# A change to a kernel

A Trainium2 kernel in raw Bass. Each change is traced through the code before it is run; then its result is given, and at the end why.

## The inputs

From the reference program:

~~~python
kernel_name = 'mk_flamingo_gated_d2_seqx_r8_9a86ac'
~~~

The reference program's inputs, by name, type and shape:

~~~text
x: float32 [4, 256, 256]
ctx_512: float32 [4, 256, 64]
g_xattn: float32 [2]
g_ffn: float32 [2]
L0_xattn_W0: float32 [8, 64, 32]
L0_xattn_a_self0: float32 [8, 32]
L0_xattn_a_neigh0: float32 [8, 32]
L0_xattn_b0: float32 [8, 32]
L0_xattn_W1: float32 [8, 256, 32]
L0_xattn_a_self1: float32 [8, 32]
L0_xattn_a_neigh1: float32 [8, 32]
L0_xattn_b1: float32 [8, 32]
L0_ffn_gate_w: float32 [704, 256]
L0_ffn_up_w: float32 [704, 256]
L0_ffn_down_w: float32 [256, 704]
L0_ffn_gate_s: float32 [704]
L0_ffn_up_s: float32 [704]
L0_ffn_down_s: float32 [256]
L1_xattn_Wq: float32 [64, 64]
L1_xattn_Wk: float32 [64, 64]
L1_xattn_gamma_raw: float32 []
L1_ffn_gate_w: float32 [8, 256]
L1_ffn_w1: float32 [8, 512, 256]
L1_ffn_w2: float32 [8, 256, 512]
L1_ffn_w3: float32 [8, 512, 256]
~~~

## The kernel

This version passes the check below. Parts that the changes do not touch are left out, as marked.

~~~python
from contextlib import ExitStack
import concourse.bass as bass
from concourse import mybir
F32, I32, U32, BF16 = mybir.dt.float32, mybir.dt.int32, mybir.dt.uint32, mybir.dt.bfloat16
ALU = mybir.AluOpType
ACT = mybir.ActivationFunctionType
AX = mybir.AxisListType
P = 128
B, N, C = 4, 256, 256
T = B * N // P
D = 64
H, FO = 8, 32
WX = H * FO + 2 * H
INTER = 704
IT = -(-INTER // P)
# ... lines 16 to 21 stand in the diff
PAIRS_MIN, PAIRS_MAX = SLOTS // P // 2, (NB - 1) // 2
PAD = 4096
HT = T // 2
# ... lines 25 to 28 left out
def rows(ap):
# ... lines 30 to 33 left out
    return flat.rearrange("(a n) -> a n", a=1).to_broadcast([P, n])
def build(nc, x_in, ctx_in, ctxT_in, g_xattn, g_ffn, gamma, w0_in, w0T_in, b0_in, w1_in, w1T_in, a_in, b1_in,
          gw_in, uw_in, dw_in, gs_in, us_in, ds_in, wq_in, wk_in, rg_in, e1_in, e3_in, e2_in,
          out, force_general=False):
    xn3_dram = nc.dram_tensor("xn3_rows", [B * N, C], F32, kind="Internal").ap()
    ctx = ExitStack()
    with ctx:
        def sb(name, shape, dt=F32):
            return ctx.enter_context(nc.sbuf_tensor(name, shape, dt))
        def sem(name):
            return ctx.enter_context(nc.semaphore(name))
        PS = ctx.enter_context(nc.psum_tensor("PS", [P, 8, 512], F32))
        ident = sb("ident", [P, P])
        ones = sb("ones", [P, P])
        before = sb("before", [P, P])
# ... lines 49 to 79 left out
        at = (7 * 1024, 3 * 1024)
        mask = [e1[:, a:a + 1024].rearrange("p (t c) -> p t c", t=HT) for a in (7 * 1024, 4 * 1024)]
        hot = [e3[:, a:a + 1024].rearrange("p (t c) -> p t c", t=HT) for a in at]
        hotT = [e2[:, a:a + 1024].rearrange("p (b m c) -> p b m c", b=2, m=2) for a in at]
# ... lines 84 to 94 left out
        hT = sb("hT", [P, IT, HN])
        w0T = wbuf[:, 0, 0:2 * D].rearrange("p (k n) -> p k n", k=2)
        avec = wbuf[:, 0, 2 * D:2 * D + 4 * 2 * H].rearrange("p (l k n) -> p l k n", l=2, k=2)
        w1T = wbuf[:, 1, :].rearrange("p (k n) -> p k n", k=2)
        z = [zb, zc]
# ... lines 100 to 106 stand in the diff
        veps = sb("veps", [P, HT])
        rstd = sb("rstd", [P, HT])
        top = sb("top", [P, HT, 8])
        lead = sb("lead", [P, 2, HT])
# ... lines 111 to 117 stand in the diff
        gEa = h0T[0][:, 0, :].rearrange("p (a n) -> p a n", a=2)
        gEb = h0T[0][:, 1, :].rearrange("p (a n) -> p a n", a=2)
        gnm = sb("gnm", [P, 2])
# ... lines 121 to 135 left out
        nb = sb("nb", [P, E, E])
        nblk = sb("nblk", [P, E])
        incl = sb("incl", [P, E])
# ... lines 139 to 144 stand in the diff
        run = sb("run", [P, E, T])
        same_e = sb("same_e", [P, E, T])
        slf = sb("slf", [P, 2 * T])
        sli = sb("sli", [P, 2 * T], I32)
        sji = sb("sji", [P, 2 * T], I32)
        spi = sb("spi", [P, 2 * T], I32)
# ... lines 151 to 176 left out
        consts = sem("consts")
# ... lines 178 to 184 left out
        qk_done = sem("qk_done")
        qk_copied = sem("qk_copied")
# ... lines 187 to 192 stand in the diff
        wa_done = sem("wa_done")
        wa_copied = sem("wa_copied")
# ... lines 195 to 217 left out
        xnT_copied = sem("xnT_copied")
# ... lines 219 to 250 left out
        hhT_copied = sem("hhT_copied")
        y_done = sem("y_done")
# ... lines 253 to 275 stand in the diff
        order = lambda names: {stage: n for n, stage in enumerate(s for s in SCHEDULE if s[0] in names)}
        LN = order(("pick", "norm_ffn", "attn_stats", "moe_stats"))
        XT = order(("turn_ffn", "turn_moe"))
# ... lines 279 to 281 left out
        def pairs_in_use(engine):
            engine.wait_ge(blocks_ready, 1)
            return engine.value_load(blocks[0:1, 1:2], min_val=PAIRS_MIN, max_val=PAIRS_MAX)
        block = ctx.enter_context(nc.Block())
        @block.sync
        def _(sp):
# ... lines 288 to 297 left out
            for w, src in ((gw, gw_in), (uw, uw_in)):
                sp.dma_start(w[:, :, :], src.rearrange("(k p) n -> p k n", p=P)).then_inc(ffn_loaded, 16)
            for v, src in ((gs, gs_in), (us, us_in)):
                sp.dma_start(v[:, :], src).then_inc(ffn_loaded, 16)
# ... lines 302 to 306 left out
            def load_expert(e):
                for w, src in ((e1, e1_in), (e3, e3_in), (e2, e2_in)):
                    sp.dma_start(w[:, e * 1024:(e + 1) * 1024], src[e]).then_inc(experts_loaded, 16)
# ... lines 310 to 314 left out
            for p, (t, n) in enumerate(PARTS):
# ... lines 316 to 322 left out
                sp.wait_ge(xn_ready, XT["turn_moe", p] + 1)
# ... lines 324 to 328 left out
        def _(pool):
            done = [0]
            def own(ins):
                done[0] += 1
                ins.then_inc(pool_done, 1)
                pool.wait_ge(pool_done, done[0])
            pool.memset(ones[:, :], 1.0).then_inc(consts, 1)
            pool.memset(nhalf[:, :], -0.5).then_inc(consts, 1)
            pool.memset(one8[:, :], 1.0).then_inc(consts, 1)
            own(pool.memset(ident[:, :], 0.0))
            pool.affine_select(out=ident[:, :], in_=ident[:, :], compare_op=ALU.not_equal, fill=1.0,
                               base=0, pattern=[[-1, P]], channel_multiplier=1).then_inc(consts, 1)
            own(pool.memset(before[:, :], 1.0))
            pool.affine_select(out=before[:, :], in_=before[:, :], compare_op=ALU.is_gt, fill=0.0,
                               base=0, pattern=[[1, P]], channel_multiplier=-1).then_inc(consts, 1)
            small = dict(allow_small_or_imprecise_dtypes=True)
            pool.iota(iota_p[:, :], [[1, P]], base=0, channel_multiplier=0, **small).then_inc(consts, 1)
            pool.iota(iota_e[:, :], [[1, E]], base=0, channel_multiplier=0, **small).then_inc(consts, 1)
            pool.iota(iota_q[:, :], [[P, E]], base=0, channel_multiplier=0, **small).then_inc(consts, 1)
            pool.iota(iota_b[:, :], [[1, NL]], base=0, channel_multiplier=0, **small).then_inc(consts, 1)
            own(pool.memset(same_e[:, :, :], 1.0))
            pool.memset(same_e[:, :, 0], 0.0).then_inc(consts, 1)
# ... lines 351 to 358 stand in the diff
                                   nhalf[:, 0:tiles], ALU.pow).then_inc(rstd_ready, 1)
            def gather(j, q):
                pool.tensor_copy(gidx[q][:, :], idsu[:, bass.ds(j, 1)]).then_inc(gidx_set, 1)
                pool.wait_ge(gidx_set, j + 1)
                pool.sem_inc(pool_passed)
                pool.indirect_dma_start(
                    out=xg[q], out_offset=None, in_=xn3_dram,
                    in_offset=bass.IndirectOffsetOnAxis(ap=gidx[q][:, 0:1], axis=0),
                    bounds_check=bound, oob_is_err=False).then_inc(gathered[q], 16)
            def scatter(j, q):
                pool.tensor_copy(sidx[q][:, :], idsu[:, bass.ds(j, 1)]).then_inc(sidx_set, 1)
# ... lines 370 to 372 left out
                pool.indirect_dma_start(
                    out=out, out_offset=bass.IndirectOffsetOnAxis(ap=sidx[q][:, 0:1], axis=0),
                    in_=yv[q], in_offset=None,
                    bounds_check=bound, oob_is_err=False, compute_op=ALU.add).then_inc(scattered[q], 16)
            bound = pool.to_reg(B * N - 1)
# ... lines 378 to 385 left out
            def pair(i, first=False):
# ... lines 387 to 407 left out
        def _(act):
# ... lines 409 to 420 left out
            def queries(h):
# ... lines 422 to 427 left out
            def sims(h):
                for q in range(4):
                    act.wait_ge(sim_done, q + 1)
                    act.activation(sim[:, 2 * q:2 * q + 2, :], PS[:, q, :].rearrange("p (a n) -> p a n", a=2),
                                   copy, scale=1.0 / 16.0).then_inc(sim_copied, 1)
            def logits(h):
                act.wait_ge(wa_done, 1)
                act.activation(w0x[:, H * FO:WX], PS[0:D, 0, 0:2 * H], copy)
                act.activation(w1x[:, :, H * FO:WX], PS[:, 0, 2 * H:6 * H].rearrange("p (k n) -> p k n", k=2),
                               copy).then_inc(wa_copied, 1)
# ... lines 438 to 445 stand in the diff
            def graph_hot(h):
                for b in range(2):
# ... lines 448 to 450 left out
            def graph_first(h):
                act.wait_ge(g0_done, h + 1)
                act.activation(g0T[h][:, :], PS[0:D, BANK[h], :], copy).then_inc(g0_copied, 1)
            def graph_hidden(h):
                act.wait_ge(gat_loaded, 16 * 4)
                act.wait_ge(h0_done, h + 1)
                for k in range(2):
                    ins = act.activation(z[h][:, k * HN:(k + 1) * HN], PS[:, BANK[h] + k, :], ACT.Exp, bias=b0[:, k:k + 1])
                ins.then_inc(h0_exp, 1)
            def graph_feat(h):
# ... lines 461 to 463 left out
            def graph_out(h):
                act.wait_ge(out1_done, h + 1)
                act.activation(z[h][:, :], PS[:, BANK[h]:BANK[h] + 2, :].rearrange("p b n -> p (b n)"), ACT.Exp).then_inc(out1_exp, 1)
            def general_path(h):
                sem_g = general[h]
                with act.Fori(0, 2) as b:
                    start = b * BATCH_STEPS + 1
                    for at in (PRE_STEPS, PRE_STEPS + H * HEAD_STEPS + MID_STEPS):
                        with act.Fori(0, H) as hd:
                            act.wait_ge(sem_g, start + hd * HEAD_STEPS + (at + 6))
                            act.activation(gEa[:, 0, :], gEb[:, 0, :], ACT.Exp, bias=gnm[:, 0:1],
                                           accum_out=gsum[:, 0:1])
                            act.activation(gEa[:, 1, :], gEb[:, 1, :], ACT.Exp, bias=gnm[:, 1:2],
                                           accum_out=gsum[:, 1:2]).then_inc(sem_g, 1)
                        act.wait_ge(sem_g, start + (at + H * HEAD_STEPS + 2))
                        act.activation(gEb[:, :, :], gEa[:, :, :], ACT.Exp).then_inc(sem_g, 1)
                act.wait_ge(sem_g, 1 + 2 * BATCH_STEPS)
            def graph_check(h):
                act.wait_ge(flag_ready, h + 1)
                r = act.value_load(flag[0:1, h:h + 1], min_val=0, max_val=1)
                with act.If(r):
                    general_path(h)
            def turn_ffn(h):
                act.wait_ge(xnT_done, XT["turn_ffn", h] + 1)
                act.activation(xnT[:, h, :, :], PS[:, 6:8, :], copy).then_inc(xnT_copied, 1)
            def turn_moe(p):
                t, n = PARTS[p]
                bank, at = TURN_BANK[p], (t % HT) * P
                act.wait_ge(xnT_done, XT["turn_moe", p] + 1)
                act.wait_ge(ffn_u_done, IT * (t // HT + 1))
                act.activation(xnT[:, t // HT, :, at:at + n * P], PS[:, bank:bank + 2, 0:n * P], copy)\
                   .then_inc(xnT_copied, 1)
            def ffn_up(h, it):
                n = h * IT + it
                M = min(P, INTER - it * P)
                act.wait_ge(ffn_g_done, n + 1)
                if n == 0:
                    act.wait_ge(scales_ready, 1)
                if n >= 2:
# ... lines 503 to 509 stand in the diff
                if name in steps:
                    steps[name](*at)
# ... lines 512 to 525 left out
            def scale_y(j, q):
                act.wait_ge(y_done, j + 1)
                act.wait_ge(coef_ready, 1)
                act.activation(yv[q], PS[:, 6 + q, 0:C], copy,
                               scale=coef[:, bass.ds(j, 1)]).then_inc(y_scaled, 1)
# ... lines 531 to 533 left out
            def pair(i, first=False):
# ... lines 535 to 554 left out
        def _(dve):
            done = [0]
            def own(ins):
                done[0] += 1
                ins.then_inc(dve_done, 1)
                dve.wait_ge(dve_done, done[0])
            def mark(ins):
                done[0] += 1
                ins.then_inc(dve_done, 1)
                return done[0]
            def after(n):
                dve.wait_ge(dve_done, n)
            def stats(src, tiles=HT, at=0):
                for i in range(tiles):
                    ins = dve.bn_stats(stat[:, at + i, :], src[:, i, :])
                own(ins)
                for i in range(tiles):
                    ins = dve.bn_aggr(mv[:, at + i, :], stat[:, at + i, :])
                own(ins)
                dve.tensor_scalar(veps[:, at:at + tiles], mv[:, at:at + tiles, 1], EPS, None, ALU.add)\
                   .then_inc(var_ready, 1)
# ... lines 576 to 624 stand in the diff
                dve.wait_ge(x_loaded[h], 16)
                stats(half(x, h))
                deviations(LN["pick", h])
                for i in range(HT):
                    ins = dve.tensor_scalar(mask[h][:, i, :], x[:, h * HT + i, :], mv[:, i, 0:1],
                                            rstd[:, i:i + 1], ALU.subtract, ALU.mult)
                own(ins)
                flat = mask[h].rearrange("p a b -> p (a b)")
                own(dve.tensor_scalar(flat, flat, 1.0, BIG, ALU.subtract, ALU.mult))
# ... lines 634 to 636 left out
                for i in range(HT):
                    ins = dve.tensor_scalar(hot[h][:, i, :], mask[h][:, i, :], top[:, i, 0:1], None, ALU.is_ge)
# ... lines 639 to 641 left out
                dve.tensor_tensor(lead[:, 1, :], top[:, :, 0], top[:, :, 1], ALU.subtract)
                own(dve.tensor_scalar(lead[:, 0, :], lead[:, 0, :], ULPS, LEAD, ALU.mult, ALU.add))
                own(dve.tensor_tensor(good[:, h, 0:HT], lead[:, 1, :], lead[:, 0, :], ALU.is_gt))
            def scales(h):
# ... lines 646 to 654 left out
            def hidden_elu(h):
                dve.wait_ge(h0_exp, h + 1)
                own(dve.tensor_scalar(z[h][:, :], z[h][:, :], 1.0, 1.0, ALU.min, ALU.subtract))
                for k in range(2):
                    ins = dve.scalar_tensor_tensor(out=h0T[h][:, k, :], in0=PS[:, BANK[h] + k, :],
                                                   scalar=b0[:, k:k + 1], in1=z[h][:, k * HN:(k + 1) * HN], op0=ALU.add, op1=ALU.max)
                ins.then_inc(h0_ready, 1)
            def graph_feat(h):
# ... lines 663 to 673 left out
                dve.tensor_scalar(gmin[:, h, 1:2], gmin[:, h, 0:1], -1.0, 1.0 if not force_general else 2.0,
                                  ALU.mult, ALU.add).then_inc(good_ready, 1)
            def graph_elu(h):
# ... lines 677 to 680 left out
            def add_graph(h):
                xh = half(xr, h).rearrange("p t c -> p (t c)")
                dve.scalar_tensor_tensor(out=xh, in0=z[h][:, :], scalar=tg[:, 0:1], in1=xh,
                                         op0=ALU.mult, op1=ALU.add).then_inc(graph_over, 1)
                dve.wait_ge(graph_over, h + 1)
            def general_path(h):
                g = general[h]
                dve.memset(gnm[:, :], 0.0).then_inc(g, 1)
                def step(at, ins):
                    ins.then_inc(g, 1)
                def heads(start, at, b):
                    with dve.Fori(0, H) as hd:
# ... lines 693 to 707 left out
                        dve.tensor_tensor(gEb[:, :, :].rearrange("p a b -> p (a b)"),
                                          gEb[:, :, :].rearrange("p a b -> p (a b)"),
                                          mask[h].rearrange("p a b -> p (a b)")[:, bass.ds(b * (2 * N), 2 * N)],
                                          ALU.add).then_inc(g, 1)
                        dve.wait_ge(g, k + 5)
                        dve.tensor_reduce(gnm[:, :], gEb[:, :, :], AX.X, ALU.max, negate=True).then_inc(g, 1)
# ... lines 714 to 722 left out
                with dve.Fori(0, 2) as b:
                    start = b * BATCH_STEPS + 1
                    dve.wait_ge(g, start)
                    dve.tensor_copy(gctxT[:, :], ctxT[:, bass.ds(b * N + h * HN, N)]).then_inc(g, 1)
# ... lines 727 to 736 left out
                    dve.tensor_scalar(gEa[:, :, :], gEb[:, :, :], -1.0, None, ALU.add).then_inc(g, 1)
                    dve.wait_ge(g, k + 4)
                    for m in range(2):
                        ins = dve.scalar_tensor_tensor(out=gout[:, m, :], in0=PS[:, 6, m * N:(m + 1) * N],
# ... lines 741 to 748 left out
                    dve.tensor_tensor(gout[:, :, :], gout[:, :, :], b1[:, :].unsqueeze(1).to_broadcast([P, 2, C]),
                                      ALU.add).then_inc(g, 1)
# ... lines 751 to 753 left out
                    dve.tensor_scalar(gEa[:, :, :], gEb[:, :, :], -1.0, None, ALU.add).then_inc(g, 1)
# ... lines 755 to 758 left out
            def graph_check(h):
                dve.wait_ge(bad_counted, h + 1)
                dve.tensor_scalar(flag[:, h:h + 1], PS[:, 3, 0:1], 1.0, None, ALU.min).then_inc(flag_ready, 1)
# ... lines 762 to 771 left out
            def norm_ffn(h):
# ... lines 773 to 777 left out
            def ffn_up(h, it):
# ... lines 779 to 786 left out
                dve.scalar_tensor_tensor(out=hT[0:M, it, :], in0=wbuf[0:M, n % 2, :], scalar=cgu[0:M, it:it + 1],
                                         in1=PS[0:M, 2 + n % 2, :], op0=ALU.mult, op1=ALU.mult)\
                   .then_inc(ffn_h_ready, 1)
            def ffn_down(p):
# ... lines 791 to 795 left out
                dve.tensor_tensor(y.rearrange("p (t c) -> p t c", t=n),
                                  PS[:, bank:bank + n // 2, :].rearrange("p b (t c) -> p (b t) c", t=2),
                                  dsr[:, :].unsqueeze(1).to_broadcast([P, n, C]), ALU.mult).then_inc(down_read, 1)
                dve.wait_ge(down_read, p + 1)
                own(dve.tensor_tensor(xp, xp, y, ALU.add))
            def attn_stats(p):
                t, n = PARTS[p]
# ... lines 803 to 810 stand in the diff
                dve.scalar_tensor_tensor(out=rs[:, 1, 0:n], in0=mv[:, cols, 0], scalar=-1.0, in1=rs[:, 0, 0:n],
                                         op0=ALU.mult, op1=ALU.mult)
                own(dve.tensor_scalar(rs[:, 2, 0:n], rs[:, 0, 0:n], 1.0, None, ALU.add))
                for i in range(n):
                    ins = dve.tensor_scalar(xr[:, t + i, :], xr[:, t + i, :], rs[:, 2, i:i + 1],
                                            rs[:, 1, i:i + 1], ALU.mult, ALU.add)
# ... lines 817 to 820 left out
                dve.scalar_tensor_tensor(out=xp, in0=PS[:, bank:bank + n // 2, :].rearrange("p b c -> p (b c)"),
                                         scalar=cc[:, 3:4], in1=xp, op0=ALU.mult, op1=ALU.add)\
# ... lines 823 to 827 left out
            def norm_moe(p):
                t, n = PARTS[p]
                if p == 0:
                    dve.wait_ge(xnT_done, XT["turn_ffn", 1] + 1)
                else:
                    dve.wait_ge(rows_stored, 16)
                    dve.wait_ge(xnT_done, XT["turn_moe", 0] + 1)
                deviations(LN["moe_stats", p])
                normalise(t, n).then_inc(xn_ready, 1)
            def choices(p):
# ... lines 838 to 843 left out
                    ins = dve.max(out=mx8[:, t, :], in_=sc[:, t, :])
                own(ins)
# ... lines 846 to 852 stand in the diff
            for stage in SCHEDULE:
                name, *at = stage
                if name in steps:
                    steps[name](*at)
                search(FILL.get(stage, 0))
            own(dve.tensor_copy(idxf[:, :, :], ix8[:, :, 0:2]))
            by_choice = lambda ap: ap.rearrange("p t k -> p k t").unsqueeze(3).to_broadcast([P, 2, T, E])
            flat4 = lambda a: a[:, :, :, :].rearrange("p k t e -> p (k t e)")
            both = lambda a: a.unsqueeze(1).to_broadcast([P, 2, T, E])
            for k in range(2):
                ins = dve.tensor_tensor(O[:, k], iota_e[:, :].unsqueeze(1).to_broadcast([P, T, E]),
                                        idxf[:, :, k].unsqueeze(2).to_broadcast([P, T, E]), ALU.is_equal)
            own(ins)
            dve.tensor_tensor(Os[:, :, :].rearrange("p e t -> p t e"), O[:, 0], O[:, 1], ALU.add)\
               .then_inc(onehots_ready, 1)
            for k in range(2):
                ins = dve.tensor_tensor(Dk[:, k], mx8[:, :, k].unsqueeze(2).to_broadcast([P, T, E]), sc[:, :, :],
                                        ALU.subtract)
# ... lines 871 to 890 left out
            for k in range(2):
                ins = dve.tensor_tensor(O[:, k], O[:, k], run[:, :, :].rearrange("p e t -> p t e"), ALU.mult)
# ... lines 893 to 901 left out
            for n in range(2):
                ins = dve.tensor_tensor(RH[:, 1 + n], RH[:, 0], token[:, n, :].unsqueeze(2).to_broadcast([P, 2 * T, NL]),
# ... lines 904 to 913 left out
            dve.tensor_tensor(idsu[:, :], lst[:, :], PS[:, 6, NL:2 * NL], ALU.add).then_inc(list_ready, 1)
# ... lines 915 to 917 left out
            dve.tensor_scalar(eoff[:, :], eblk[:, :], float(E - 1), 1024.0, ALU.min, ALU.mult).then_inc(eoff_ready, 1)
# ... lines 919 to 923 left out
            for k in range(2):
                ins = dve.tensor_tensor(Fk[:, k], mx8[:, :, k].unsqueeze(2).to_broadcast([P, T, E]), ab[:, :, :],
# ... lines 926 to 939 left out
            for n in range(3):
                ins = dve.tensor_tensor(RH[:, 3 + n], RH[:, 0], parts[:, n, :].unsqueeze(2).to_broadcast([P, 2 * T, NL]),
# ... lines 942 to 945 left out
            for n in range(1, 3):
                ins = dve.tensor_tensor(coef[:, :], coef[:, :], PS[:, 7, n * NL:(n + 1) * NL], ALU.add)
# ... lines 948 to 950 left out
            def gate(j, me):
                dve.wait_ge(silu_tanh, j + 1)
                dve.scalar_tensor_tensor(out=wbuf[:, me, :], in0=th[:, me, :], scalar=1.0, in1=PS[:, me, :],
                                         op0=ALU.add, op1=ALU.mult).then_inc(w_ready, 1)
# ... lines 955 to 958 left out
            def pair(i, first=False):
# ... lines 960 to 968 left out
        def _(pe):
            def queries(h):
# ... lines 971 to 975 left out
            def sims(h):
# ... lines 977 to 984 left out
            def logits(h):
                pe.wait_ge(logits_loaded, 48)
                pe.wait_ge(sim_copied, 2)
# ... lines 988 to 999 left out
            def graph_hot(h):
# ... lines 1001 to 1007 left out
            def graph_first(h):
# ... lines 1009 to 1015 left out
            def graph_hidden(h):
# ... lines 1017 to 1021 left out
            def graph_feat(h):
# ... lines 1023 to 1030 left out
            def graph_out(h):
# ... lines 1032 to 1085 left out
            def graph_check(h):
                pe.wait_ge(good_ready, h + 1)
                pe.wait_ge(sim_copied, 4)
                pe.matmul(PS[:, 3, 0:1], ones[:, :], gmin[:, h, 1:2], start=True, stop=True).then_inc(bad_counted, 1)
                if h == 1:
                    pe.wait_ge(xnT_copied, 1)
# ... lines 1092 to 1102 left out
            def turn_ffn(h):
# ... lines 1104 to 1106 left out
            def ffn_up(h, it):
                n = h * IT + it
                M = min(P, INTER - it * P)
                if n >= 2:
                    pe.wait_ge(ffn_h_ready, n - 1)
                if it == 0:
                    pe.wait_ge(xnT_copied, XT["turn_ffn", h] + 1)
                for w, bank, ready in ((gw, n % 2, ffn_g_done), (uw, 2 + n % 2, ffn_u_done)):
                    for k in range(2):
                        mm = pe.matmul(PS[0:M, bank, :], w[:, k, it * P:it * P + M], xnT[:, h, k, :],
                                       start=(k == 0), stop=(k == 1))
                    mm.then_inc(ready, 1)
            def ffn_down(p):
                t, n = PARTS[p]
                pe.wait_ge(ffn_h_ready, IT * (t // HT + 1))
                if p == 1:
                    pe.wait_ge(down_read, 1)
                for i in range(t % HT, t % HT + n):
                    for it in range(IT):
                        K = min(P, INTER - it * P)
                        mm = pe.matmul(PS[:, 4 + i // 2, (i % 2) * 256:(i % 2 + 1) * 256],
# ... lines 1128 to 1133 stand in the diff
                    pe.wait_ge(scores_read, 1)
                pe.wait_ge(a2_ready, HT * (h + 1))
                for b in range(2):
                    pe.matmul(PS[:, 6 + b, :], ident[:, :],
                              a2[:, h * HT + 2 * b:h * HT + 2 * b + 2, :].rearrange("p t n -> p (t n)"),
                              start=True, stop=False, skip_group_check=True)
                    for m in range(2):
                        for n in range(2):
                            mm = pe.matmul(PS[:, 6 + b, m * 256 + n * P:m * 256 + (n + 1) * P],
                                           a2[:, h * HT + 2 * b + n, m * P:(m + 1) * P], ident[:, :],
                                           start=False, stop=(m == 1 and n == 1), skip_group_check=True)
                mm.then_inc(a2T_done, 1)
            def turn_moe(p):
                t, n = PARTS[p]
                turn_tokens(XT["turn_moe", p], TURN_BANK[p], t % HT, n)
            def router(p):
                t, n = PARTS[p]
                pe.wait_ge(xnT_copied, XT["turn_moe", p] + 1)
                pe.wait_ge(router_loaded, 16)
                for i in range(n):
                    at = (t % HT + i) * P
                    for k in range(2):
# ... lines 1156 to 1168 stand in the diff
            pe.wait_ge(onehots_ready, 1)
            pe.wait_ge(down_read, len(PARTS))
            Os_flat = Os[:, :, :].rearrange("p e t -> p (e t)")
            pe.matmul(PS[:, 4, 0:E * T], ones[:, :], Os_flat, start=True, stop=True).then_inc(count_done, 1)
# ... lines 1173 to 1183 left out
            def turn_x(j, q):
                for k in range(2):
                    mm = pe.transpose(PS[:, 4, q * 256 + k * P:q * 256 + (k + 1) * P], xg[q][:, k * P:(k + 1) * P],
                                      ident[:, :])
                mm.then_inc(xgT_done, 1)
            def up(w, bank, q, at, ready):
                for k in range(2):
                    mm = pe.matmul(PS[:, bank + q, :], xgT[q][:, k, :], w[:, bass.ds(at + k * F, F)],
                                   start=(k == 0), stop=(k == 1))
                mm.then_inc(ready, 1)
            def turn_h(j, q):
                pe.wait_ge(gated, j + 1)
                for k in range(4):
                    mm = pe.transpose(PS[:, 5, k * P:(k + 1) * P], hh[q][:, k * P:(k + 1) * P], ident[:, :])
                mm.then_inc(hhT_done, 1)
            def down(j, q, at):
                pe.wait_ge(hhT_copied, j + 1)
                for k in range(4):
                    mm = pe.matmul(PS[:, 6 + q, 0:C], hhT[q][:, k * P:(k + 1) * P],
                                   e2[:, bass.ds(at + k * C, C)], start=(k == 0), stop=(k == 3))
                mm.then_inc(y_done, 1)
            def expert(j):
                return pe.value_load(eoff[0:1, bass.ds(j, 1)], min_val=0, max_val=(E - 1) * 1024)
            pe.wait_ge(eoff_ready, 1)
# ... lines 1208 to 1217 stand in the diff
            turn_x(1, 1)
            up(e3, 2, 0, at, up3_done)
            def pair(i, first=False):
                for q in range(2):
                    j = i * 2 + (1 + q)
                    me, other = (q + 1) % 2, q
                    at = expert(j)
# ... lines 1225 to 1227 left out
                    up(e1, 0, me, at, up1_done)
# ... lines 1229 to 1233 left out
                    up(e3, 2, me, at, up3_done)
                    last = expert(j - 1)
# ... lines 1236 to 1248 left out
_OUT = "out_0_dram"
def kernel(**inputs):
# ... lines 1251 to 1263 left out
    def expert(w, k):
        e, n, kp = w.shape
        return w.reshape(e, n, k, P).transpose(0, 3, 2, 1).reshape(e, P, k * n)
# ... lines 1267 to 1285 left out
    args = [nc.dram_tensor(k, v.shape, mybir.dt.from_np(v.dtype), kind="ExternalInput").ap()
            for k, v in arrays.items()]
    args.append(nc.dram_tensor(_OUT, [B * N, C], F32, kind="ExternalOutput").ap())
# ... lines 1289 to 1291 left out
~~~

## The check

Each version is built for the chip and then run in the instruction-level simulator with its race detector on. The run must end, and the outputs must be finite and agree with the reference within bounds. A version can fail by a data race, a semaphore race, a deadlock, NaN or inf, wrong values, a read of memory that it has not written, or a refusal by the build. The simulator fills memory that was never written with NaN and refuses most reads of bytes that still belong to an earlier tile.

## Change 1, to the kernel above

~~~diff
--- before.py
+++ after.py
@@ -16,6 +16,8 @@
 E, F = 8, 512
 TOPK = max(1, int(N * 0.3))
 ROUNDS = -(-TOPK // 8)
+GUESS, AIM, SLOPE = 0.524, TOPK - 8, 100.0
+HUGE = 2.0 ** 100
 SLOTS = 2 * B * N
 NB = SLOTS // P + E - 1
 NL = NB + 2
@@ -100,7 +102,19 @@
         sim = sb("sim", [P, T, N])
         work = sb("work", [P, 2, N])
         a2 = sb("a2", [P, T, N])
-        top8 = sb("top8", [P, 2, 8])
+        row_stat = sb("row_stat", [P, T, 6])
+        row_mv = sb("row_mv", [P, T, 2])
+        row_dev = sb("row_dev", [P, T])
+        half_power = sb("half_power", [P, T])
+        guess = sb("guess", [P, T])
+        bar = sb("bar", [P, 4, T])
+        signs = sb("signs", [P, T])
+        step = sb("step", [P, T])
+        above = sb("above", [P, T])
+        top16 = sb("top16", [P, T, 16])
+        found = sb("found", [P, 2, T])
+        iota_16 = sb("iota_16", [P, 16])
+        top8 = sb("top8", [P, 8])
         rs = sb("rs", [P, 3, HT])
         stat = sb("stat", [P, HT, 6])
         mv = sb("mv", [P, HT, 2])
@@ -111,7 +125,7 @@
         good = sb("good", [P, 2, HT + 2 * HT * 2 * H])
         gsm = sb("gsm", [P, 2 * HT * 2 * H])
         gmin = sb("gmin", [P, 2, 2])
-        flag = sb("flag", [P, 2], I32)
+        flag = sb("flag", [P, 3], I32)
         gctxT = sb("gctxT", [D, N])
         gfeat = feat[0][:, 0:2, :]
         gD = sb("gD", [P, 2, P])
@@ -139,6 +153,7 @@
         base = sb("base", [P, E])
         one8 = sb("one8", [P, E])
         ecmp = sb("ecmp", [P, NL, E])
+        which = ecmp[:, 0:T * 16 // E, :].rearrange("p a b -> p (a b)").rearrange("p (t n) -> p t n", t=T)
         eblk = sb("eblk", [P, NL])
         eoff = sb("eoff", [P, NL], I32)
         blocks = sb("blocks", [P, 2], I32)
@@ -187,6 +202,14 @@
         sim_done = sem("sim_done")
         sim_copied = sem("sim_copied")
         sig_ready = sem("sig_ready")
+        row_var_ready = sem("row_var_ready")
+        row_dev_ready = sem("row_dev_ready")
+        guess_ready = sem("guess_ready")
+        row_counted = sem("row_counted")
+        found_ready = sem("found_ready")
+        lost_counted = sem("lost_counted")
+        lost_ready = sem("lost_ready")
+        full_search = sem("full_search")
         a2_ready = sem("a2_ready")
         a2T_done = sem("a2T_done")
         x3_ready = sem("x3_ready")
@@ -253,23 +276,25 @@
         y_scaled = sem("y_scaled")
         sidx_set = sem("sidx_set")
         scattered = [sem(f"scattered{q}") for q in range(2)]
-        CONSTS = 13
+        CONSTS = 15
         BANK = (6, 4)
         WARM_UP = 12
         PARTS = ((0, HT), (HT, HT // 2), (HT + HT // 2, HT // 2))
         TURN_BANK = (6, 0, 2)
         SCHEDULE = ([("queries", 0), ("pick", 0), ("graph_hot", 0), ("pick", 1), ("graph_first", 0),
-                     ("graph_hidden", 0), ("hidden_elu", 0), ("sims", 0), ("graph_hot", 1), ("logits", 0),
-                     ("scales", 0), ("graph_first", 1), ("graph_feat", 0),
-                     ("graph_hidden", 1), ("hidden_elu", 1), ("sigmoids", 0), ("graph_out", 0), ("graph_feat", 1),
-                     ("graph_elu", 0), ("graph_out", 1),
-                     ("graph_check", 0), ("norm_ffn", 0), ("turn_ffn", 0), ("graph_elu", 1)]
-                    + [("ffn_up", 0, 0), ("graph_check", 1), ("norm_ffn", 1), ("ffn_up", 0, 1), ("ffn_up", 0, 2), ("turn_ffn", 1)]
-                    + [("ffn_up", 0, it) for it in range(3, IT)]
+                     ("graph_hidden", 0), ("hidden_elu", 0), ("sims", 0), ("graph_hot", 1), ("spread", 0),
+                     ("logits", 0),
+                     ("scales", 0), ("graph_first", 1), ("count", 0), ("graph_feat", 0), ("move", 1),
+                     ("graph_hidden", 1), ("hidden_elu", 1), ("count", 1), ("graph_out", 0),
+                     ("graph_feat", 1), ("graph_elu", 0), ("move", 2), ("graph_out", 1),
+                     ("graph_check", 0), ("norm_ffn", 0), ("turn_ffn", 0), ("graph_elu", 1), ("sigmoids", 0)]
+                    + [("ffn_up", 0, 0), ("graph_check", 1), ("norm_ffn", 1), ("ffn_up", 0, 1), ("ffn_up", 0, 2),
+                       ("turn_ffn", 1), ("ffn_up", 0, 3), ("lost", 0), ("ffn_up", 0, 4), ("ffn_up", 0, 5),
+                       ("keep", 0), ("keep", 1)]
                     + [("ffn_down", 0), ("attn_stats", 0), ("ffn_up", 1, 0), ("kept", 0), ("attn", 0),
                        ("moe_stats", 0), ("ffn_up", 1, 1), ("norm_moe", 0), ("ffn_up", 1, 2), ("turn_moe", 0),
                        ("ffn_up", 1, 3), ("router", 0), ("ffn_up", 1, 4), ("choices", 0), ("ffn_up", 1, 5)]
-                    + [("ffn_down", 1), ("attn_stats", 1), ("ffn_down", 2), ("attn_stats", 2), ("kept", 1), ("attn", 1),
+                    + [("ffn_down", 1), ("attn_stats", 1), ("kept", 1), ("ffn_down", 2), ("attn_stats", 2), ("attn", 1),
                        ("moe_stats", 1), ("attn", 2), ("moe_stats", 2), ("norm_moe", 1), ("turn_moe", 1),
                        ("norm_moe", 2), ("turn_moe", 2), ("router", 1), ("router", 2), ("choices", 1),
                        ("choices", 2)])
@@ -351,8 +376,14 @@
             pool.iota(token[:, 0, :], [[0, 2], [1, T]], base=1, channel_multiplier=0, **small).then_inc(consts, 1)
             pool.iota(token[:, 1, :], [[0, 2 * T]], base=0, channel_multiplier=1, **small).then_inc(consts, 1)
             pool.memset(zc[:, 0:2 * C], 0.0).then_inc(consts, 1)
+            pool.memset(half_power[:, :], 0.5).then_inc(consts, 1)
+            pool.iota(iota_16[:, :], [[1, 16]], base=0, channel_multiplier=0, **small).then_inc(consts, 1)
             pool.wait_ge(consts, CONSTS)
             for (name, i), n in LN.items():
+                if (name, i) == ("norm_ffn", 0):
+                    pool.wait_ge(row_var_ready, 1)
+                    pool.tensor_tensor(row_dev[:, :], row_mv[:, :, 1], half_power[:, :], ALU.pow)\
+                        .then_inc(row_dev_ready, 1)
                 first, tiles = (PARTS[i][0] % HT, PARTS[i][1]) if name in ("attn_stats", "moe_stats") else (0, HT)
                 pool.wait_ge(var_ready, n + 1)
                 pool.tensor_tensor(rstd[:, first:first + tiles], veps[:, first:first + tiles],
@@ -438,8 +469,14 @@
                 act.wait_ge(st0_done, 1)
                 act.activation(st0[:, :, :], PS[:, 1, 0:T * 2 * H].rearrange("p (t n) -> p t n", t=T),
                                copy).then_inc(st0_copied, 1)
+            def count(n):
+                act.wait_ge(guess_ready, n + 1)
+                for t in range(T):
+                    ins = act.activation(a2[:, t, :], sim[:, t, :], ACT.Sign, bias=bar[:, n, t:t + 1],
+                                         accum_out=signs[:, t:t + 1])
+                ins.then_inc(row_counted, 1)
             def sigmoids(h):
-                act.wait_ge(sim_copied, 4)
+                act.wait_ge(row_counted, 2)
                 act.activation(a2[:, :, :], sim[:, :, :], ACT.Tanh, scale=0.5).then_inc(act_done, 1)
                 act.wait_ge(act_done, 1)
                 act.activation(a2[:, :, :], a2[:, :, :], copy, bias=1.0).then_inc(sig_ready, 1)
@@ -503,7 +540,7 @@
                     act.wait_ge(ffn_h_ready, n - 1)
                 act.activation(th[0:M, n % 2, :], PS[0:M, n % 2, :], ACT.Tanh,
                                scale=hgs[0:M, it:it + 1]).then_inc(ffn_tanh, 1)
-            steps = dict(queries=queries, sims=sims, logits=logits, sigmoids=sigmoids, graph_hot=graph_hot, graph_first=graph_first,
+            steps = dict(queries=queries, sims=sims, count=count, logits=logits, sigmoids=sigmoids, graph_hot=graph_hot, graph_first=graph_first,
                          graph_hidden=graph_hidden, graph_feat=graph_feat, graph_out=graph_out,
                          graph_check=graph_check, turn_ffn=turn_ffn, ffn_up=ffn_up, turn_moe=turn_moe)
             for name, *at in SCHEDULE:
@@ -576,49 +613,98 @@
             def deviations(n):
                 search(FILL.get(("deviation", n), 0))
                 dve.wait_ge(rstd_ready, n + 1)
-            FILL = {("hidden_elu", 0): 2, ("graph_feat", 0): 2, ("hidden_elu", 1): 1, ("graph_feat", 1): 1,
-                    ("graph_check", 0): 0, ("graph_check", 1): 1, ("norm_ffn", 0): 3,
-                    ("norm_ffn", 1): 1, ("ffn_down", 0): 1, ("attn", 0): 1}
-            FILL.update({("ffn_up", h, it): 1 for h in range(2) for it in range(IT)})
-            FILL.update({("ffn_up", 0, IT - 1): 7, ("ffn_up", 1, IT - 1): 7})
-            FILL.update({("deviation", n): 1 for n in range(2, 8)})
+            FILL = {("norm_ffn", 0): 2, ("graph_elu", 1): 1, ("norm_ffn", 1): 1, ("ffn_up", 0, 0): 1,
+                    ("ffn_up", 0, 1): 1, ("ffn_up", 0, 2): 1, ("ffn_up", 0, 3): 9}
             def half(t, h):
                 return t[:, h * HT:(h + 1) * HT, :]
-            def thresholds():
-                k = (TOPK - 1) % 8
+            def spread(h):
+                dve.wait_ge(sim_copied, 4)
+                for t in range(T):
+                    ins = dve.bn_stats(row_stat[:, t, :], sim[:, t, :])
+                own(ins)
+                for t in range(T):
+                    ins = dve.bn_aggr(row_mv[:, t, :], row_stat[:, t, :])
+                ins.then_inc(row_var_ready, 1)
+                dve.wait_ge(row_dev_ready, 1)
+                own(dve.scalar_tensor_tensor(out=guess[:, :], in0=row_dev[:, :], scalar=-GUESS, in1=row_mv[:, :, 0],
+                                             op0=ALU.mult, op1=ALU.subtract))
+                dve.tensor_copy(bar[:, 0, :], guess[:, :]).then_inc(guess_ready, 1)
+            def move(n):
+                dve.wait_ge(row_counted, n)
+                own(dve.tensor_scalar(step[:, :], signs[:, :], 0.5 / SLOPE, (N / 2 - AIM) / SLOPE, ALU.mult, ALU.add))
+                own(dve.tensor_tensor(step[:, :], step[:, :], row_dev[:, :], ALU.mult))
+                own(dve.tensor_tensor(guess[:, :], guess[:, :], step[:, :], ALU.subtract))
+                dve.tensor_copy(bar[:, n, :], guess[:, :]).then_inc(guess_ready, 1)
+            def below():
+                own(dve.tensor_scalar(guess[:, :], guess[:, :], -1.0, None, ALU.mult))
                 for t in range(0, T, 2):
-                    removed = [None, None]
+                    pair = ((0, t), (1, t + 1))
+                    for q, i in pair:
+                        ins = dve.tensor_scalar(work[:, q, :], sim[:, i, :], guess[:, i:i + 1], 0.0, ALU.is_ge, ALU.add,
+                                                accum_out=above[:, i:i + 1])
+                        n = mark(ins)
+                    after(n)
+                    for q, i in pair:
+                        n = mark(dve.scalar_tensor_tensor(out=work[:, q, :], in0=work[:, q, :], scalar=-HUGE,
+                                                          in1=sim[:, i, :], op0=ALU.mult, op1=ALU.add))
+                    yield
+                    after(n)
+                    for q, i in pair:
+                        n = mark(dve.max(out=top16[:, i, 0:8], in_=work[:, q, :]))
+                    after(n)
+                    for q, i in pair:
+                        n = mark(dve.match_replace(out=work[:, q, :], in_to_replace=top16[:, i, 0:8],
+                                                   in_values=work[:, q, :], imm_value=-HUGE))
+                    yield
+                    after(n)
+                    for q, i in pair:
+                        n = mark(dve.max(out=top16[:, i, 8:16], in_=work[:, q, :]))
+                    after(n)
+                own(dve.tensor_scalar(above[:, :], above[:, :], -1.0, float(TOPK - 1), ALU.mult, ALU.add))
+                own(dve.tensor_tensor(which[:, :, :], iota_16[:, :].unsqueeze(1).to_broadcast([P, T, 16]),
+                                      above[:, :].unsqueeze(2).to_broadcast([P, T, 16]), ALU.is_equal))
+                own(dve.tensor_reduce(found[:, 0, :], which[:, :, :], AX.X, ALU.add))
+                own(dve.tensor_tensor(which[:, :, :], which[:, :, :], top16[:, :, :], ALU.mult))
+                own(dve.tensor_reduce(bar[:, 3, :], which[:, :, :], AX.X, ALU.add))
+                own(dve.tensor_reduce(found[:, 1, 0:1], found[:, 0, :], AX.X, ALU.min))
+                dve.tensor_scalar(found[:, 1, 1:2], found[:, 1, 0:1], -1.0, 1.0 if not force_general else 2.0,
+                                  ALU.mult, ALU.add).then_inc(found_ready, 1)
+                yield
+            searching = below()
+            STEPS = 2 * (T // 2) + 1
+            steps_done = [0]
+            def search(n):
+                while n and steps_done[0] < STEPS:
+                    next(searching)
+                    steps_done[0] += 1
+                    n -= 1
+            def search_in_full():
+                one = 2 * ROUNDS
+                for t in range(T):
                     for r in range(ROUNDS):
-                        found = []
-                        for q in range(2):
-                            if r:
-                                after(removed[q])
-                            src = work[:, q, :] if r else sim[:, t + q, :]
-                            found.append(mark(dve.max(out=top8[:, q, :], in_=src)))
-                        for q in range(2):
-                            after(found[q])
-                            if r < ROUNDS - 1:
-                                src = work[:, q, :] if r else sim[:, t + q, :]
-                                removed[q] = mark(dve.match_replace(out=work[:, q, :], in_to_replace=top8[:, q, :],
-                                                                    in_values=src, imm_value=-3.4e38))
-                            else:
-                                if t == 0 and q == 0:
-                                    dve.wait_ge(sig_ready, 1)
-                                dve.scalar_tensor_tensor(out=a2[:, t + q, :], in0=sim[:, t + q, :],
-                                                         scalar=top8[:, q, k:k + 1], in1=a2[:, t + q, :],
-                                                         op0=ALU.is_ge, op1=ALU.mult).then_inc(a2_ready, 1)
-                        yield
-            searching = thresholds()
-            rounds_done = [0]
-            def search(n):
-                for _ in range(n):
-                    if rounds_done[0] < ROUNDS * T // 2:
-                        if rounds_done[0] == 0:
-                            dve.wait_ge(sim_copied, 4)
-                        if rounds_done[0] and rounds_done[0] % ROUNDS == 0:
-                            dve.wait_ge(a2_ready, 2 * (rounds_done[0] // ROUNDS))
-                        next(searching)
-                        rounds_done[0] += 1
+                        src = work[:, 0, :] if r else sim[:, t, :]
+                        if t or r:
+                            dve.wait_ge(full_search, t * one + 2 * r)
+                        dve.max(out=top8[:, :], in_=src).then_inc(full_search, 1)
+                        dve.wait_ge(full_search, t * one + 2 * r + 1)
+                        if r < ROUNDS - 1:
+                            dve.match_replace(out=work[:, 0, :], in_to_replace=top8[:, :], in_values=src,
+                                              imm_value=-HUGE).then_inc(full_search, 1)
+                    k = (TOPK - 1) % 8
+                    dve.tensor_copy(bar[:, 3, t:t + 1], top8[:, k:k + 1]).then_inc(full_search, 1)
+                dve.wait_ge(full_search, T * one)
+            def keep(h):
+                if h == 0:
+                    search(STEPS)
+                    dve.wait_ge(lost_counted, 1)
+                    dve.tensor_scalar(flag[:, 2:3], PS[:, 6, 0:1], 1.0, None, ALU.min).then_inc(lost_ready, 1)
+                    dve.wait_ge(lost_ready, 1)
+                    with dve.If(dve.value_load(flag[0:1, 2:3], min_val=0, max_val=1)):
+                        search_in_full()
+                    dve.wait_ge(sig_ready, 1)
+                for t in range(h * HT, (h + 1) * HT):
+                    dve.scalar_tensor_tensor(out=a2[:, t, :], in0=sim[:, t, :], scalar=bar[:, 3, t:t + 1],
+                                             in1=a2[:, t, :], op0=ALU.is_ge, op1=ALU.mult).then_inc(a2_ready, 1)
             def pick(h):
                 if h == 0:
                     dve.wait_ge(consts, CONSTS)
@@ -803,8 +889,6 @@
                 stats(xr[:, t:t + n, :], n, t % HT)
             def attn(p):
                 t, n = PARTS[p]
-                while rounds_done[0] < ROUNDS * HT // 2 * (t // HT + 1):
-                    search(1)
                 deviations(LN["attn_stats", p])
                 cols = slice(t % HT, t % HT + n)
                 own(dve.tensor_scalar(rs[:, 0, 0:n], rstd[:, cols], cc[:, 2:3], None, ALU.mult))
@@ -846,7 +930,7 @@
                 for t in range(t0, t0 + n):
                     ins = dve.max_index(out=ix8[:, t, :], in_max=mx8[:, t, :], in_values=sc[:, t, :])
                 own(ins)
-            steps = dict(pick=pick, scales=scales, hidden_elu=hidden_elu, graph_feat=graph_feat,
+            steps = dict(pick=pick, spread=spread, move=move, keep=keep, scales=scales, hidden_elu=hidden_elu, graph_feat=graph_feat,
                          graph_elu=graph_elu, graph_check=graph_check, norm_ffn=norm_ffn, ffn_up=ffn_up,
                          ffn_down=ffn_down, attn_stats=attn_stats, attn=attn, moe_stats=moe_stats, norm_moe=norm_moe,
                          choices=choices)
@@ -1128,6 +1212,10 @@
                                        hT[0:K, it, i * P:(i + 1) * P], dw[0:K, it, :],
                                        start=(it == 0), stop=(it == IT - 1))
                 mm.then_inc(down_done, 1)
+            def lost(h):
+                pe.wait_ge(xnT_copied, XT["turn_ffn", 1] + 1)
+                pe.wait_ge(found_ready, 1)
+                pe.matmul(PS[:, 6, 0:1], ones[:, :], found[:, 1, 1:2], start=True, stop=True).then_inc(lost_counted, 1)
             def kept(h):
                 pe.wait_ge(xnT_copied, XT["turn_ffn", 1] + 1)
                 if h == 1:
@@ -1156,13 +1244,15 @@
                         mm = pe.matmul(PS[:, TURN_BANK[p], i * E:(i + 1) * E], xnT[:, t // HT, k, at:at + P],
                                        rg[:, k, :], start=(k == 0), stop=(k == 1))
                 mm.then_inc(scores_done, 1)
+            def open_clock_gate(n):
+                for _ in range(n):
+                    pe.matmul(PS[:, 7, 0:P], ones[:, :], ident[:, :], start=True, stop=True)
             steps = dict(queries=queries, sims=sims, logits=logits, graph_hot=graph_hot, graph_first=graph_first,
                          graph_hidden=graph_hidden, graph_feat=graph_feat, graph_out=graph_out,
-                         graph_check=graph_check, turn_ffn=turn_ffn, ffn_up=ffn_up, ffn_down=ffn_down, kept=kept,
+                         graph_check=graph_check, turn_ffn=turn_ffn, ffn_up=ffn_up, ffn_down=ffn_down, lost=lost, kept=kept,
                          turn_moe=turn_moe, router=router)
             pe.wait_ge(consts, CONSTS)
-            for _ in range(WARM_UP):
-                pe.matmul(PS[:, 7, 0:P], ones[:, :], ident[:, :], start=True, stop=True)
+            open_clock_gate(WARM_UP)
             for name, *at in SCHEDULE:
                 if name in steps:
                     steps[name](*at)
@@ -1208,10 +1298,10 @@
             pe.wait_ge(rank_done, 1)
             pe.wait_ge(list_ready, 1)
             pe.wait_ge(experts_loaded, 16 * 3 * E)
+            at = expert(0)
             pe.wait_ge(gathered[0], 16)
             turn_x(0, 0)
             pe.wait_ge(xgT_copied, 1)
-            at = expert(0)
             up(e1, 0, 0, at, up1_done)
             block_list(1, 3, 3)
             pe.wait_ge(gathered[1], 16)
~~~

### Trace

1. The hunks in order.
 - Constants: GUESS 0.524, AIM, SLOPE, HUGE.
 - SBUF: `row_stat`, `row_mv`, `row_dev`, `half_power`, `guess`, `bar`, `signs`, `step`, `above`, `top16`, `found`, `iota_16`; `top8` shrinks.
 - `flag` grows to 3 columns. `which` is a view of `ecmp`.
 - Eight semaphores are added.
 - `CONSTS` becomes 15. SCHEDULE gains spread, count, move, lost and keep; `sigmoids` and `("kept", 1)` move.
 - Pool: two constants and one `pow`.
 - ACT: `count`; `sigmoids` has a new wait.
 - DVE: the old search is replaced, FILL changes, `attn` loses its loop.
 - PE: `lost` (bank 6), `open_clock_gate`, and `at = expert(0)` earlier.

2. Constants. The Pool increments before were ones, nhalf, one8, ident, before, four iotas, same_e, two token iotas and zc: 13. `half_power` and `iota_16` make 15. The Pool reads `half_power` after `pool.wait_ge(consts, CONSTS)`, and DVE passes the same wait in `pick(0)`. Closed.

3. Sizes. TOPK = int(76.8) = 76, ROUNDS = 10, AIM = 68, NB = 16 + 7 = 23, NL = 25. `which` takes `ecmp[:, 0:16, :]`, 16 of 25 rows, 128 elements = 8 x 16. In bounds. New SBUF is a little over 1 KiB per partition; the total cannot be formed from the printed lines.

4. `spread`. DVE waits `sim_copied` 4, runs eight `bn_stats` under `own`, then eight `bn_aggr` with the last raising `row_var_ready`. Can the Pool reach its wait? The LN order is pick 0, pick 1, norm_ffn 0, and the wait sits before norm_ffn 0. Both picks precede `spread` on DVE, so the Pool gets there. It writes `row_dev` and raises `row_dev_ready`; DVE waits 1 before the first read. That chain also covers the DVE read of `row_mv`. The `guess` result is -0.524*dev - mean, a negated threshold, written under `own`, then copied to `bar[:, 0, :]` with `guess_ready` = 1.

5. `count(0)` on ACT waits `guess_ready` 1. Sign(sim + bar) is summed into `signs[:, t]` for t = 0..7, and the last raises `row_counted` to 1. Who else touches a2? Its scratch output is only ACT's here. The bias is a [P,1] fp32 operand, which ScalarE takes, and the Trainium skill's ScalarE page lists an accumulator output, and sign in its precision table. Legal.

6. `move(1)` waits `row_counted` 1. signs = 2*above - 256, so step = signs/200 + 60/100 = (above - 68)/100. Multiplied by dev and subtracted from the negated threshold, it raises the threshold when too many are above. The sign is right. Each result is under `own` before the next use. `bar[:, 1, :]` is another row, so no ACT read is overwritten. `count(1)` waits `guess_ready` 2, which follows DVE's read of `signs`; so `signs` and a2 are overwritten in order. `move(2)` waits `row_counted` 2 and writes row 2. `sigmoids` waits `row_counted` 2 before Tanh overwrites a2. No pair is left unordered.

7. Deadlock among these?
 - ACT: sims 0, graph_hot 1, logits, graph_first 1, count 0, graph_feat 0, graph_hidden 1, count 1, graph_out 0, graph_feat 1.
 - DVE: hidden_elu 0, spread, scales, graph_feat 0, move 1, hidden_elu 1, graph_feat 1, graph_elu 0, move 2.

 Count 0 needs spread, which needs sims 0, earlier on ACT. Move 1 needs count 0, and count 0 needs nothing at or after scales. Hidden_elu 1 needs ACT graph_hidden 1, before count 1; count 1 needs move 1, before hidden_elu 1 on DVE. Graph_elu 0 needs graph_out 0, behind count 0 and count 1. No cycle shows in the printed waits.

8. `below()`. The first `search` is after norm_ffn 0, later than move 2. `guess` is negated under `own`. For t = 0: `tensor_scalar` gives a 0/1 mask and `above`, `after(n)`, then mask * -2^100 + sim. An element below the threshold becomes -0 + sim, exact; one at or above becomes about -2^100, finite. After the yield comes `after(n)`, max into 0:8, `after(n)`, match_replace, yield, `after(n)`, max into 8:16, `after(n)`. Next pair (t = 2): `work` is rewritten only after that last wait. At t = 6 the same. The Trainium skill's VectorE page warns that the pipe flush does not make a same-engine read-after-write safe; every dependent pair here has a semaphore wait.

9. Selection. `above` becomes 75 - count; `which` is iota_16 equal to it; the 76th largest is the below-list entry at that index. Example: above = 68 gives index 7. The product with 0 is a signed zero, even for -2^100, so the sum is exactly the 76th value. A count outside 60..75 gives found = 0. `found[:, 0, :]` is reduced by min to `found[:, 1, 0:1]`, then 1 - min to column 1. Columns 2..7 of `found[:, 1]` are never read. Every read byte is written.

10. Trips of the generator. STEPS = 9: eight yields plus the last. FILL gives 2 (norm_ffn 0), 1, 1, 1, 1, 1 = 7 after ffn_up 0 2, then up to 9 after ffn_up 0 3, so the ninth runs there. PE `lost` follows its ffn_up 0 3 and waits `found_ready` 1. DVE needs only ffn_up 0 3 from PE to get there. No deadlock.

11. Bank 6. `lost` writes `PS[:, 6, 0:1]` after `xnT_copied` 2, when ACT has copied turn_ffn 1 out of banks 6 and 7. DVE reads it after `lost_counted` 1. Next PE work is ffn_up on banks 0..3 and ffn_down 0 on 4 and 5; `kept(0)` writes bank 6 after `pe.wait_ge(a2_ready, 4)`, raised only after `dve.wait_ge(lost_ready, 1)`. The PSUM page's same-bank rule is satisfied: no two engines meet there.

12. The fallback. Does its count close? Per t: ten max, nine match_replace, one copy = 20 = `one`. At t = 0, r = 1 the wait is 2, after max and replace. At t = 3, r = 9: wait 78, max makes 79, wait 79, copy makes 80; t = 4 waits 80. The end waits 160. k = 75 % 8 = 3 is the right column. Only `full_search` is used inside the If, so `dve_done` does not depend on the branch. Either branch leaves the exact threshold.

13. `keep`. `sig_ready` 1 precedes the in-place a2 update; `bar[:, 3, :]` is waited for through `own` or 160. a2_ready reaches 4, then 8. `sigmoids` is on ACT before ffn_up 0 0 and depends only on count 1, so `keep(0)` is not stuck.

14. `kept(1)` before ffn_down 2. It waits `scores_read` 1 and a2_ready 8. Choices 0 precedes ffn_up 1 5 on DVE, and ffn_down 1 already needed ffn_h_ready 12. Banks 6 and 7 are not touched by ffn_down 2 (bank 5). The reader of the old contents, attn 0, precedes turn_moe 0, whose result was copied before the router wrote its scores. The scores read is what the wait covers. Closed.

15. Removed waits. The DVE waits on `sim_copied` and `a2_ready` in `search` go with the old search; `spread` holds the former and the latter guarded nothing that remains. `attn` needs a2T from PE, which waits for `keep`. No printed line still names `rounds_done`.

16. `at = expert(0)` now precedes the gathered wait but follows `pe.wait_ge(eoff_ready, 1)`. The value is the same. `open_clock_gate(12)` issues the same twelve matmuls.

17. Weighing. No fault was found in the printed lines. The riskiest new access is bank 6 shared by `lost`, DVE and `kept`, closed by the `lost_ready` wait ahead of the a2_ready increments. What remains is unseen aliases of `work` or a2, and builder limits on DVE branches. The forecast is a pass.

Verdict before the run: it passes the check (chance of passing: 83 in 100).

### Result

The version passed the check.

## Why change 1 passed

A near version deadlocked:

~~~text
DeadlockException: Deadlock detected!
simulate(): machine quiescent with 49 timeline(s) still parked — deadlock:
  core 0 I-132: parked on SemWait { wait: SyncWait { sync_type: semaphore, id: 110, ant_name: Some("consts"), wait_mode: sem_ge_imm, wait_value: Some(15), wait_reg: None }, receive_overhead_ns: 35 }
  core 0 I-2002: parked on SemWait { wait: SyncWait { sync_type: semaphore, id: 110, ant_name: Some("consts"), wait_mode: sem_ge_imm, wait_value: Some(15), wait_reg: None }, receive_overhead_ns: 29 }
[cut]
~~~

From that version to this one:

~~~diff
--- before.py
+++ after.py
@@ -377,5 +377,4 @@
             pool.iota(token[:, 1, :], [[0, 2 * T]], base=0, channel_multiplier=1, **small).then_inc(consts, 1)
             pool.memset(zc[:, 0:2 * C], 0.0).then_inc(consts, 1)
-            pool.wait_ge(consts, CONSTS)
             pool.memset(half_power[:, :], 0.5).then_inc(consts, 1)
             pool.iota(iota_16[:, :], [[1, 16]], base=0, channel_multiplier=0, **small).then_inc(consts, 1)
@@ -682,19 +681,17 @@
             def search_in_full():
                 one = 2 * ROUNDS
-                dve.memset(top8[:, :], 0.0).then_inc(full_search, 1)
-                with dve.Fori(0, T) as t:
-                    at = t * one + 1
-                    row = sim[:, :, :].rearrange("p t n -> p (t n)")[:, bass.ds(t * N, N)]
+                for t in range(T):
                     for r in range(ROUNDS):
-                        dve.wait_ge(full_search, at + 2 * r)
-                        dve.max(out=top8[:, :], in_=work[:, 0, :] if r else row).then_inc(full_search, 1)
-                        dve.wait_ge(full_search, at + (2 * r + 1))
+                        src = work[:, 0, :] if r else sim[:, t, :]
+                        if t or r:
+                            dve.wait_ge(full_search, t * one + 2 * r)
+                        dve.max(out=top8[:, :], in_=src).then_inc(full_search, 1)
+                        dve.wait_ge(full_search, t * one + 2 * r + 1)
                         if r < ROUNDS - 1:
-                            dve.match_replace(out=work[:, 0, :], in_to_replace=top8[:, :],
-                                              in_values=work[:, 0, :] if r else row, imm_value=-HUGE)\
-                               .then_inc(full_search, 1)
+                            dve.match_replace(out=work[:, 0, :], in_to_replace=top8[:, :], in_values=src,
+                                              imm_value=-HUGE).then_inc(full_search, 1)
                     k = (TOPK - 1) % 8
-                    dve.tensor_copy(bar[:, 3, bass.ds(t, 1)], top8[:, k:k + 1]).then_inc(full_search, 1)
-                dve.wait_ge(full_search, T * one + 1)
+                    dve.tensor_copy(bar[:, 3, t:t + 1], top8[:, k:k + 1]).then_inc(full_search, 1)
+                dve.wait_ge(full_search, T * one)
             def keep(h):
                 if h == 0:
~~~

The change raises `CONSTS` from 13 to 15, and every engine that waits on `consts` needs all fifteen increments. The easiest break was the order inside the Pool block. In the passing code, `half_power` and `iota_16` raise `consts` before `pool.wait_ge(consts, CONSTS)`, so thirteen older increments plus two reach 15.

The near version had an extra `pool.wait_ge(consts, CONSTS)` between the `zc` memset and the `half_power` memset. By then only thirteen increments had been issued. The two that were missing stood behind the wait on the same instruction stream, so the Pool waited for its own later instructions. The message shows I-132 and I-2002 both parked on `consts` with `wait_value: Some(15)`. One is likely the Pool and the other another engine's wait for the same constants, but the message names no engine.

The deciding rule comes from the code and the message: an engine cannot pass a wait whose remaining increments it issues itself afterwards. In the kernel before the change `CONSTS` was 13 and all thirteen increments preceded the single wait.

The other dependences close as well. `guess_ready` and `row_counted` alternate between DVE and ACT, and `lost_ready` precedes the `a2_ready` increments that let `kept` reuse bank 6.

On a chip. No chip run of this version is shown, and a pass in the simulator leaves that open.

The trace in hindsight. The forecast was right. Step 2 decided it: the count of 13 plus `half_power` and `iota_16` is 15, with no increment left after the Pool's wait, though the step did not say that the position of that wait was the risk. The result settles the doubts in step 17 about unseen aliases and DVE branches as far as the check goes. Step 14 leaned on left-out lines for where `scores_read` is raised and for the readers of banks 6 and 7. Step 12 traced the fallback by reading; whether a run takes that branch is not shown.

To carry over. When a change raises the total that a shared setup semaphore must reach, count the increments that the waiting engine itself issues before each of its waits, and check that none of the required ones stands after a wait.
